# A change to a kernel

A Trainium2 kernel in raw Bass. Each change is traced through the code before it is run; then its result is given, and at the end why.

## The inputs

From the reference program:

~~~python
kernel_name = 'mk_conv_seq_d4_conv_nhwc512_r4_6b8c22'
~~~

The reference program's inputs, by name, type and shape:

~~~text
x: float32 [8, 16, 16, 128]
L0_conv_gn_gamma: float32 [128]
L0_conv_gn_beta: float32 [128]
L0_conv_wq: float32 [128, 128]
L0_conv_bq: float32 [128]
L0_conv_wk: float32 [128, 128]
L0_conv_bk: float32 [128]
L0_conv_wv: float32 [128, 128]
L0_conv_bv: float32 [128]
L1_conv_Wq: float32 [128, 16]
L1_conv_bq: float32 [16]
L1_conv_Wk: float32 [128, 16]
L1_conv_bk: float32 [16]
L1_conv_Wv: float32 [128, 128]
L1_conv_bv: float32 [128]
L1_conv_gamma: float32 [1]
L2_conv_Wb: float32 [128, 16]
L2_conv_Wc: float32 [128, 16]
L2_conv_Wd: float32 [128, 128]
L2_conv_gamma: float32 [1]
L3_conv_w_q: float32 [128, 128]
L3_conv_b_q: float32 [128]
L3_conv_w_k: float32 [128, 128]
L3_conv_b_k: float32 [128]
L3_conv_w_v: float32 [128, 128]
L3_conv_b_v: float32 [128]
L3_conv_w_o: float32 [128, 128]
L3_conv_b_o: float32 [128]
~~~

## The kernel

This version passes the check below. Parts that the changes do not touch are left out, as marked.

~~~python
import numpy as np
import concourse.bass as bass
from concourse import mybir
from contextlib import ExitStack
IMAGES, SIDE, C = 8, 16, 128
TOK = SIDE * SIDE
TILES = TOK // 128
GROUPS = 16
GN_EPS = 1e-3
DQK = C // 8
HEADS, DH = 8, 16
PSIDE = SIDE // 2
PTOK = PSIDE * PSIDE
HKEY = PTOK // HEADS
KEYS = HKEY * HEADS
STRIPS, STRIP = 4, 32
HALVES = HEADS // STRIPS
HTOK = TOK // HEADS
PAIRS = HEADS // 2
BANKS = 8
BLK_ROWS = 128 // SIDE
HALF = IMAGES // 2
BIG = float(2 ** 100)
PARTS = 3
def constants():
    n = np.full(PSIDE, 3.0)
    n[-1] = 2.0
    f = {"ident": np.eye(128), "group_avg": np.kron(np.eye(GROUPS), np.full((C // GROUPS,) * 2, GROUPS / C)),
         "inv_count": np.broadcast_to((1.0 / np.outer(n, n)).reshape(1, PTOK), (128, PTOK))}
    left, right = np.zeros((128, 128)), np.zeros((128, 128))
    rows = np.kron(np.eye(BLK_ROWS), np.ones((1, SIDE)))
    left[:BLK_ROWS], left[BLK_ROWS] = rows, 1.0
    right[:BLK_ROWS], right[BLK_ROWS] = rows * BIG, -BIG
    chunk = np.zeros((128, HEADS * 2 * PTOK))
    for part in range(PARTS):
        chunk[STRIP * part:STRIP * part + HEADS] = np.kron(np.eye(HEADS), np.ones((1, 2 * PTOK)))
    b = {"mask_left": left, "mask_right": right, "chunk_of": chunk}
    return {k: v.astype(np.float32) for k, v in f.items()}, {k: v.astype(np.float32) for k, v in b.items()}
def arrange(i):
    def column(v):
        out = np.zeros((128, 1), np.float32)
        out[:v.shape[0], 0] = v
        return out
    def everywhere(v):
        return np.broadcast_to(v.reshape(1, -1), (128, v.size))
    def strips(w):
        out = np.zeros((w.shape[0], HEADS, STRIP), np.float32)
        out[:, :, 0:DH] = w.reshape(-1, HEADS, DH)
        return out.reshape(w.shape[0], HALVES * 128)
    def pair(k, v):
        both = np.stack([k.reshape(-1, HEADS, DH), v.reshape(-1, HEADS, DH)], axis=2)
        return np.repeat(both[:, :, None], STRIPS, axis=2)
# ... lines 53 to 57 left out
    bkv3 = np.zeros((128, 128), np.float32)
    for part in range(PARTS):
        bkv3[STRIP * part:STRIP * part + HEADS] = pair(i["L3_conv_b_k"], i["L3_conv_b_v"]).reshape(HEADS, 128)
    return [
        {"w0q": i["L0_conv_wq"], "w0k": i["L0_conv_wk"], "w0v": i["L0_conv_wv"],
         "gn_gamma": column(i["L0_conv_gn_gamma"]), "gn_beta": column(i["L0_conv_gn_beta"]),
         "bq0": column(i["L0_conv_bq"]), "bk0": column(i["L0_conv_bk"]), "bv0": column(i["L0_conv_bv"]),
         "bq1": column(i["L1_conv_bq"]), "bk1": column(i["L1_conv_bk"]), "bv1": column(i["L1_conv_bv"]),
         "gamma1": everywhere(i["L1_conv_gamma"]), "gamma2": everywhere(i["L2_conv_gamma"]), "bq3": bq3.T},
        {"w1qk": qk1, "w1v": i["L1_conv_Wv"], "w2qk_turned": turned2, "w2v": i["L2_conv_Wd"]},
        {"w3q": strips(i["L3_conv_w_q"]), "w3o": i["L3_conv_w_o"], "bo3": everywhere(i["L3_conv_b_o"]), "bkv3": bkv3,
         "w3kv": pair(i["L3_conv_w_k"], i["L3_conv_w_v"]).reshape(128, HEADS * 128)},
    ]
def build(nc, x, packs, out):
    f32, bf16 = mybir.dt.float32, mybir.dt.bfloat16
    ALU, ACT, AX = mybir.AluOpType, mybir.ActivationFunctionType, mybir.AxisListType
    x_v = x.rearrange("b (t a) w c -> (a w) b t c", t=TILES)
    out_v = out.rearrange("b (t a) w c -> b (a w) t c", t=TILES)
    ctx = ExitStack()
    with ctx:
        def sb(name, shape, dt=f32):
            return ctx.enter_context(nc.sbuf_tensor(name, shape, dt))
        def sem(name):
            return ctx.enter_context(nc.semaphore(name))
        CONST_F, CONST_B, W0, W12, W3 = range(5)
        packed = [sb(f"packed{n}", [128, ap.shape[1]], bf16 if n == CONST_B else f32) for n, (ap, _) in enumerate(packs)]
        part = {name: packed[n][:, a:b] for n, (_, where) in enumerate(packs) for name, (a, b) in where.items()}
        ident, group_avg, inv_count = part["ident"], part["group_avg"], part["inv_count"]
        mask_l, mask_r = part["mask_left"][0:BLK_ROWS + 1, :], part["mask_right"][0:BLK_ROWS + 1, :]
        chunk_of = part["chunk_of"][0:STRIP * PARTS, :]
        bkv3 = part["bkv3"][0:STRIP * PARTS, :]
# ... lines 89 to 91 left out
        x_in = [x_all[:, g] for g in range(IMAGES)]
        xT = [sb(f"xT{g}", [128, TOK]) for g in range(IMAGES)]
        qT = [sb(f"qT{g}", [128, 2, TOK]) for g in range(IMAGES)]
# ... lines 95 to 100 left out
        stats = sb("stats", [128, IMAGES, 2, 3])
        means = sb("means", [128, IMAGES])
        spread = sb("spread", [128, IMAGES, 2])
        scale_gn, shift_gn = sb("scale_gn", [128, IMAGES]), sb("shift_gn", [128, IMAGES])
        var_gn, neg_half = sb("var_gn", [128, IMAGES]), sb("neg_half", [128, HALF])
        warm = sb("warm", [128, 1])
        poolT = [sb(f"poolT{i}", [128, 2, PSIDE, PSIDE]) for i in range(IMAGES // 2)]
        kdiag = [sb(f"kdiag{i}", [128, STRIPS, 2 * HEADS * KEYS]) for i in range(IMAGES // 2)]
        vdiag = [sb(f"vdiag{i}", [128, 2 * HEADS, 2, DH + 1]) for i in range(IMAGES // 2)]
        q2v = [probT[g][:, 1, :] for g in range(IMAGES)]
        poolW = [prob[g][:, 0, 0:SIDE * PSIDE].rearrange("p (h w) -> p h w", w=PSIDE) for g in range(IMAGES)]
        o_tok, oT, y = v, [qT[g][:, 0, :] for g in range(IMAGES)], x_in
        bank = [ctx.enter_context(nc.psum_tensor(f"bank{b}", [128, 512], f32)) for b in range(BANKS)]
        steps = [("norm", 0, 0), ("qk", 0, 4), ("v", 0, 4), ("scores", 0, 4), ("scale", 0, 3), ("probT", 0, 3), ("o", 0, 3)]
        for layer in (1, 2):
            steps += [("qkv", layer, 3), ("scores", layer, 3), ("scale", layer, 2), ("probT", layer, 3), ("o", layer, 2)]
        steps += [("pool", 3, 0), ("kv", 3, 3), ("q", 3, 1), ("vd", 3, 2), ("scores3", 3, 1), ("probT3", 3, 4), ("pv", 3, 3),
                  ("oT", 3, 3), ("y", 3, 2)]
        due, start = [], 0
        for n, (kind, layer, distance) in enumerate(steps):
            start += distance
            for g in range(IMAGES):
                if kind not in ("kv", "vd"):
                    due.append((start + g, -n, kind, layer, g))
                elif g % 2:
                    due.append((start + g, -n, kind, layer, g - 1))
        sequence = [task[2:] for task in sorted(due)]
        sequence.insert(sequence.index(("qkv", 1, 0)), ("setup", 1, 0))
        sequence.insert(sequence.index(("scores", 2, 0)), ("setup", 2, 0))
        order = [("xT", 0, 0), ("xT", 0, 2)]
        order += [("group mean", 0, 0), ("xT", 0, 4), ("group var", 0, 0), ("xT", 0, 6)]
        order += [("group mean", 0, HALF), ("group var", 0, HALF), ("w2g", 2, 0)]
        parts_of = {"kv": ("kv0", "kv1"), "scores3": ("scores0", "scores1"), "probT3": ("probT0", "probT1"),
                    "norm": (), "scale": (), "pool": (), "setup": ()}
        for step, layer, g in sequence:
            order += [(kind, layer, g) for kind in parts_of.get(step, (step,))]
        place = {tile: n for n, tile in enumerate(order)}
        filled = [sem(f"filled{b}") for b in range(BANKS)]
        drained = [sem(f"drained{b}") for b in range(BANKS)]
        def psum(kind, layer, g=0):
            return bank[place[kind, layer, g] % BANKS]
        def filled_by(kind, layer, g=0):
            return filled[place[kind, layer, g] % BANKS], 1
        def drained_by(kind, layer, g=0):
            return drained[place[kind, layer, g] % BANKS], 1
        def count(kind, layer, g=0):
            return place[kind, layer, g] // BANKS + 1
        def wait_filled(eng, kind, layer, g=0):
            eng.wait_ge(filled[place[kind, layer, g] % BANKS], count(kind, layer, g))
        def wait_drained(eng, kind, layer, g=0):
            eng.wait_ge(drained[place[kind, layer, g] % BANKS], count(kind, layer, g))
        def view(ap, n):
            return ap.rearrange("p (n f) -> p n f", n=n)
        s_packed = [sem(f"packed_loaded{n}") for n in range(len(packs))]
        s_x = [sem(f"x_loaded{g}") for g in range(IMAGES)]
        s_y = sem("y_stored")
        s_half, s_zero, s_ones, s_bkv = sem("half_set"), sem("zeros_set"), sem("ones_set"), sem("kv_bias_step")
        s_gated, s_bias = sem("gates_applied"), sem("biases_scaled")
        s_norm, s_moments, s_rstd, s_factors, s_normed = (sem(n) for n in (
            "norm_step", "channel_moments", "inverse_deviations", "norm_factors", "x_normed"))
        s_qk1 = sem("qk1_ready")
        s_max, s_inv, s_scaled0, s_scaled1 = (sem(n) for n in ("max_ready", "inv_ready", "prob0_scaled", "prob1_scaled"))
        s_pool = sem("pool_step")
        s_strips, s_max3, s_exp3, s_inv3 = sem("kdiag_strips"), sem("max3_ready"), sem("exp3_ready"), sem("inv3_ready")
        def nth(step, layer, g):
            return [(s, l, n) for s, l, n in sequence if s == step].index((step, layer, g)) + 1
        def keys_of(layer):
            return 128 if layer == 1 else TOK
        def kv_strip(g, k, b):
            at, half = slice(STRIP * b, STRIP * b + STRIP), HEADS // 2
            to = kdiag[g // 2][at, b, :].rearrange("p (j c m) -> p c j m", c=HEADS, m=HKEY)[:, half * k:half * k + half, :, :]
            return to, psum(f"kv{k}", 3, g)[at, :].rearrange("p (c j m) -> p c j m", c=half, m=HKEY)
        POOL_STEPS = 5
        KV_BIAS_STEPS = 1 + PARTS * (PARTS - 1)
        DVE_STRIPS = 2
        EARLY, LATE = 2, 2
        block = ctx.enter_context(nc.Block())
        def clear_kdiag(eng, g):
            at = slice(g % 2 * HEADS * KEYS, (g % 2 + 1) * HEADS * KEYS)
            eng.memset(kdiag[g // 2][:, :, at], 0.0).then_inc(s_zero, 1)
        @block.sync
        def _(sp):
            for g in range(0, IMAGES, 4):
                sp.dma_start(x_all[:, g:g + 2], x_v[:, g:g + 2]).then_inc(s_x[g], 16)
            sp.dma_start(packed[W12][:, :], packs[W12][0]).then_inc(s_packed[W12], 16)
            sp.dma_start(packed[CONST_B][:, :], packs[CONST_B][0]).then_inc(s_packed[CONST_B], 16)
            for g in range(IMAGES):
                wait_drained(sp, "y", 3, g)
                sp.dma_start(out_v[g], y[g][:, :, :]).then_inc(s_y, 16)
            sp.wait_ge(s_y, 16 * IMAGES)
        @block.gpsimd
        def _(pool):
            nc.gpsimd.memset(neg_half[:, :], -0.5).then_inc(s_half, 1)
            pool.wait_ge(s_half, 1)
            for g in range(EARLY, IMAGES - LATE):
                clear_kdiag(nc.gpsimd, g)
            for n in range(2):
                wait_drained(pool, "group var", 0, n * HALF)
                at = slice(n * HALF, (n + 1) * HALF)
                nc.gpsimd.tensor_tensor(var_gn[:, at], var_gn[:, at], neg_half[:, :], ALU.pow).then_inc(s_rstd, 1)
            pool.wait_ge(s_packed[W12], 16)
            pool.wait_ge(s_packed[W0], 16)
            for w, gate in (("w1v", "gamma1"), ("w2v", "gamma2")):
                nc.gpsimd.tensor_scalar(part[w], part[w], part[gate], None, ALU.mult).then_inc(s_gated, 1)
            for step, layer, g in sequence:
                if step == "scale":
                    pool.wait_ge(s_inv, nth("scale", layer, g))
                    p = prob[g][:, 1, 0:keys_of(layer)]
                    nc.gpsimd.tensor_tensor(p, p, inv[g][:, 1, 0:1].broadcast_to([128, keys_of(layer)]), ALU.mult)\
                        .then_inc(s_scaled1, 1)
                if step == "setup" and layer == 1:
                    for late in range(IMAGES - LATE, IMAGES):
                        clear_kdiag(nc.gpsimd, late)
                    for i in range(IMAGES // 2):
                        nc.gpsimd.memset(vdiag[i][:, :, :, :], 0.0).then_inc(s_zero, 1)
                if step == "pool":
                    wait_drained(pool, "o", 2, g)
                    xi = xT[g][:, :].rearrange("p (h w) -> p h w", w=SIDE)
                    w, p = poolW[g], poolT[g // 2][:, g % 2, :, :]
                    first = g * POOL_STEPS
                    nc.gpsimd.tensor_tensor(w[:, :, :], xi[:, :, 0::2], xi[:, :, 1::2], ALU.add).then_inc(s_pool, 1)
                    pool.wait_ge(s_pool, first + 1)
                    nc.gpsimd.tensor_tensor(w[:, :, 0:PSIDE - 1], w[:, :, 0:PSIDE - 1], xi[:, :, 2::2], ALU.add)\
                        .then_inc(s_pool, 1)
                    pool.wait_ge(s_pool, first + 2)
                    nc.gpsimd.tensor_tensor(p, w[:, 0::2, :], w[:, 1::2, :], ALU.add).then_inc(s_pool, 1)
                    pool.wait_ge(s_pool, first + 3)
                    nc.gpsimd.tensor_tensor(p[:, 0:PSIDE - 1, :], p[:, 0:PSIDE - 1, :], w[:, 2::2, :], ALU.add).then_inc(s_pool, 1)
                    pool.wait_ge(s_pool, first + 4)
                    nc.gpsimd.tensor_tensor(p, p, view(inv_count, PSIDE), ALU.mult).then_inc(s_pool, 1)
        @block.scalar
        def _(act):
            act.dma_start(packed[CONST_F][:, :], packs[CONST_F][0]).then_inc(s_packed[CONST_F], 16)
            for g in range(2, IMAGES, 4):
                act.dma_start(x_all[:, g:g + 2], x_v[:, g:g + 2]).then_inc(s_x[g], 16)
            act.dma_start(packed[W0][:, :], packs[W0][0]).then_inc(s_packed[W0], 16)
            act.dma_start(packed[W3][:, :], packs[W3][0]).then_inc(s_packed[W3], 16)
            def normalise(g):
                wait_filled(act, "xT", 0, g - g % 2)
                act.wait_ge(s_factors, g // HALF + 1)
                last = nc.scalar.activation(xT[g][:, :], view(psum("xT", 0, g - g % 2)[:, :], 2)[:, g % 2, :], ACT.Identity,
                                            bias=shift_gn[:, g:g + 1], scale=scale_gn[:, g:g + 1])
                last.then_inc(*(drained_by("xT", 0, g - 1) if g % 2 else (s_normed, 1)))
            def values(layer, g):
                kind = "v" if layer == 0 else "qkv"
                wait_filled(act, kind, layer, g)
                ps = psum(kind, layer, g)
                if layer == 0:
                    last = nc.scalar.activation(v[g][:, :, :], view(ps[:, 0:TOK], TILES), ACT.Copy)
                elif layer == 1:
                    act.wait_ge(s_qk1, g + 1)
                    last = nc.scalar.activation(v[g][:, :, :], view(ps[:, TOK:], TILES), ACT.Copy)
                else:
                    last = nc.scalar.activation(q2v[g], ps[:, :], ACT.Copy)
                last.then_inc(*drained_by(kind, layer, g))
            def exponentials(layer, g):
                keys = keys_of(layer)
                act.wait_ge(s_max, nth("scores", layer, g))
                for t in range(TILES):
                    last = nc.scalar.activation(prob[g][:, t, 0:keys], psum("scores", layer, g)[:, keys * t:keys * t + keys],
                                                ACT.Exp, bias=negmax[g][:, t, 0:1], accum_out=total[g][:, t:t + 1])
                last.then_inc(*drained_by("scores", layer, g))
            def kv_strips(g):
                for k in range(2):
                    wait_filled(act, f"kv{k}", 3, g)
                    for b in range(DVE_STRIPS, STRIPS):
                        if b == STRIPS - 1:
                            act.wait_ge(s_strips, g + k + 1)
                        last = nc.scalar.activation(*kv_strip(g, k, b), ACT.Copy)
                    last.then_inc(*drained_by(f"kv{k}", 3, g))
            def queries3(g):
                wait_filled(act, "q", 3, g)
                for a in range(HALVES):
                    last = nc.scalar.activation(qT[g][:, a, :], psum("q", 3, g)[:, TOK * a:TOK * a + TOK], ACT.Identity,
                                                bias=part["bq3"][:, a:a + 1], scale=float(DH) ** -0.5)
                last.then_inc(*drained_by("q", 3, g))
            def values3(g):
                wait_filled(act, "vd", 3, g)
                ps = psum("vd", 3, g)[:, 0:2 * PAIRS * STRIP].rearrange("p (i e) -> p i e", e=STRIP)
                vd = vdiag[g // 2][:, :, :, :].rearrange("p (i two) c e -> p i two c e", two=2)
                for c2 in range(2):
                    for odd in range(2):
                        last = nc.scalar.activation(vd[KEYS * c2:KEYS * c2 + KEYS, :, odd, c2, 0:DH],
                                                    ps[KEYS * odd:KEYS * odd + KEYS, :, DH:], ACT.Copy)
                last.then_inc(*drained_by("vd", 3, g))
            act.wait_ge(s_packed[CONST_F], 16)
            nc.scalar.activation(warm[:, :], ident[:, 0:1], ACT.Exp)
            for step, layer, g in sequence:
# ... lines 289 to 294 left out
                if step == "probT":
                    wait_filled(act, "probT", layer, g)
                    keys = TILES * keys_of(layer)
                    nc.scalar.activation(probT[g][:, 0, 0:keys], psum("probT", layer, g)[:, 0:keys], ACT.Copy)\
                        .then_inc(*drained_by("probT", layer, g))
                if step == "kv":
                    if g == 0:
                        act.wait_ge(s_zero, IMAGES + IMAGES // 2)
                    kv_strips(g)
                if step == "q":
                    if g == 0:
                        act.wait_ge(s_bias, 2)
                    queries3(g)
                if step == "vd":
                    values3(g)
                if step == "scores3":
                    for t in range(TILES):
                        wait_drained(act, f"scores{t}", 3, g)
                        nc.scalar.activation(prob[g][:, t, :], prob[g][:, t, :], ACT.Exp).then_inc(s_exp3, 1)
                if step == "probT3":
                    for t in range(TILES):
                        wait_filled(act, f"probT{t}", 3, g)
                        nc.scalar.activation(probT[g][:, t, :], psum(f"probT{t}", 3, g)[:, :], ACT.Copy)\
                            .then_inc(*drained_by(f"probT{t}", 3, g))
                if step == "oT":
                    wait_filled(act, "oT", 3, g)
                    nc.scalar.activation(oT[g], psum("oT", 3, g)[:, 0:TOK], ACT.Copy).then_inc(*drained_by("oT", 3, g))
        @block.vector
        def _(dve):
            steps = [0]
            def link(ins):
                ins.then_inc(s_norm, 1)
                steps[0] += 1
                dve.wait_ge(s_norm, steps[0])
            def moments(g):
                wait_filled(dve, "xT", 0, g - g % 2)
                nc.vector.bn_stats(stats[:, g, :, :], view(psum("xT", 0, g - g % 2)[:, :], 2)[:, g % 2, :]).then_inc(s_moments, 1)
            def deviations(g):
                at = slice(g, g + HALF)
                wait_filled(dve, "group mean", 0, g)
                link(nc.vector.tensor_scalar(means[:, at], psum("group mean", 0, g)[:, 0:HALF], 0.5, None, ALU.mult))
                link(nc.vector.tensor_tensor(spread[:, at, :], stats[:, at, :, 1],
                                             means[:, at].unsqueeze(2).broadcast_to([128, HALF, 2]), ALU.subtract))
                link(nc.vector.tensor_tensor(spread[:, at, :], spread[:, at, :], spread[:, at, :], ALU.mult))
                nc.vector.scalar_tensor_tensor(out=spread[:, at, :], in0=stats[:, at, :, 2], scalar=2.0 / TOK, in1=spread[:, at, :],
                                               op0=ALU.mult, op1=ALU.add).then_inc(*drained_by("group mean", 0, g))
            def variances(g):
                at = slice(g, g + HALF)
                wait_filled(dve, "group var", 0, g)
                nc.vector.tensor_scalar(var_gn[:, at], psum("group var", 0, g)[:, 0:HALF], 0.5, GN_EPS, ALU.mult, ALU.add)\
                    .then_inc(*drained_by("group var", 0, g))
            def factors(g):
                at = slice(g, g + HALF)
                dve.wait_ge(s_packed[W0], 16)
                dve.wait_ge(s_rstd, g // HALF + 1)
                link(nc.vector.tensor_scalar(scale_gn[:, at], var_gn[:, at], part["gn_gamma"], None, ALU.mult))
                link(nc.vector.tensor_tensor(means[:, at], means[:, at], scale_gn[:, at], ALU.mult))
                nc.vector.tensor_scalar(shift_gn[:, at], means[:, at], -1.0, part["gn_beta"], ALU.mult, ALU.add).then_inc(s_factors, 1)
            def prepare():
                nc.vector.tensor_scalar(part["bv1"], part["bv1"], part["gamma1"], None, ALU.mult).then_inc(s_bias, 1)
                nc.vector.tensor_scalar(part["bq3"], part["bq3"], float(DH) ** -0.5, None, ALU.mult).then_inc(s_bias, 1)
                dve.wait_ge(s_packed[W3], 16)
                nc.vector.tensor_copy(bkv3_parts[:, :], bkv3).then_inc(s_bkv, 1)
                done = 1
                for k in range(1, PARTS):
                    for at in (slice(STRIP * p, STRIP * p + STRIP) for p in range(k, PARTS)):
                        dve.wait_ge(s_bkv, done)
                        nc.vector.tensor_tensor(bkv3[at], bkv3[at], bkv3_parts[at, :], ALU.subtract).then_inc(s_bkv, 1)
                        dve.wait_ge(s_bkv, done + 1)
                        nc.vector.tensor_copy(bkv3_parts[at, :], bkv3[at]).then_inc(s_bkv, 1)
                        done += 2
                assert done == KV_BIAS_STEPS
                dve.wait_ge(s_bias, 2)
            def ones():
                dve.wait_ge(s_zero, IMAGES + IMAGES // 2)
                for i in range(IMAGES // 2):
                    for c2 in range(2):
                        nc.vector.memset(vdiag[i][KEYS * c2:KEYS * c2 + KEYS, :, c2, DH:DH + 1], 1.0).then_inc(s_ones, 1)
            def queries_keys(layer, g):
                if layer == 0:
                    wait_filled(dve, "qk", 0, g)
                    ps = psum("qk", 0, g)
                    nc.vector.tensor_scalar(qT[g][:, 0, :], ps[:, 0:TOK], part["bq0"], float(C) ** -0.5, ALU.add, ALU.mult)
                    nc.vector.tensor_scalar(qT[g][:, 1, :], ps[:, TOK:], part["bk0"], None, ALU.add).then_inc(*drained_by("qk", 0, g))
                if layer == 1:
                    wait_filled(dve, "qkv", 1, g)
                    ps = psum("qkv", 1, g)
                    nc.vector.tensor_scalar(qT[g][0:DQK, 0, :], ps[0:DQK, 0:TOK], part["bq1"][0:DQK], 0.0, ALU.add, ALU.max)
                    nc.vector.tensor_scalar(qT[g][0:DQK, 1, :], ps[STRIP:STRIP + DQK, 0:TOK], part["bk1"][0:DQK], 0.0,
                                            ALU.add, ALU.max).then_inc(s_qk1, 1)
            def maxima(layer, g):
                wait_filled(dve, "scores", layer, g)
                nc.vector.tensor_reduce(out=negmax[g][:, :, 0], in_=view(psum("scores", layer, g)[:, 0:TILES * keys_of(layer)], TILES),
                                        op=ALU.max, axis=AX.X, negate=True).then_inc(s_max, 1)
            def scale_prob(layer, g):
                wait_drained(dve, "scores", layer, g)
                nc.vector.reciprocal(inv[g][:, :, 0], total[g][:, :]).then_inc(s_inv, 1)
                dve.wait_ge(s_inv, nth("scale", layer, g))
                p = prob[g][:, 0, 0:keys_of(layer)]
                nc.vector.tensor_scalar(p, p, inv[g][:, 0, 0:1], None, ALU.mult).then_inc(s_scaled0, 1)
            def update(layer, g):
                wait_filled(dve, "o", layer, g)
                ps = psum("o", layer, g)[:, 0:TOK]
                if layer < 2:
                    last = nc.vector.scalar_tensor_tensor(out=xT[g][:, :], in0=ps, scalar=part[("bv0", "bv1")[layer]],
                                                          in1=xT[g][:, :], op0=ALU.add, op1=ALU.add)
                else:
                    last = nc.vector.tensor_tensor(xT[g][:, :], ps, xT[g][:, :], ALU.add)
                last.then_inc(*drained_by("o", layer, g))
            def scores3(g, t):
                wait_filled(dve, f"scores{t}", 3, g)
                s3 = view(psum(f"scores{t}", 3, g)[:, :], HEADS)
                nc.vector.tensor_reduce(out=negmax[g][:, t, :], in_=s3, op=ALU.max, axis=AX.X, negate=True).then_inc(s_max3, 1)
                dve.wait_ge(s_max3, TILES * g + t + 1)
                nc.vector.tensor_tensor(view(prob[g][:, t, :], HEADS), s3,
                                        negmax[g][:, t, :].unsqueeze(2).broadcast_to([128, HEADS, KEYS]), ALU.add)\
                    .then_inc(*drained_by(f"scores{t}", 3, g))
            def outputs3(g):
                wait_filled(dve, "pv", 3, g)
                pv = psum("pv", 3, g)[:, 0:TILES * HEADS * (DH + 1)].rearrange("p (c e) -> p c e", e=DH + 1)
                inv3 = inv[g][:, :, :].rearrange("p t c -> p (t c)")
                nc.vector.reciprocal(inv3, pv[:, :, DH]).then_inc(s_inv3, 1)
                dve.wait_ge(s_inv3, g + 1)
                nc.vector.tensor_tensor(o_tok[g][:, :, :].rearrange("p t (c d) -> p (t c) d", d=DH), pv[:, :, 0:DH],
                                        inv3.unsqueeze(2).broadcast_to([128, TILES * HEADS, DH]), ALU.mult)\
                    .then_inc(*drained_by("pv", 3, g))
# ... lines 421 to 433 left out
            factors(HALF)
            wait_filled(dve, "w2g", 2)
            nc.vector.tensor_copy(w2g[:, :], psum("w2g", 2)[:, 0:C]).then_inc(*drained_by("w2g", 2))
            for step, layer, g in sequence:
                if step in ("qk", "qkv"):
# ... lines 439 to 447 left out
                if step == "kv":
                    for k in range(2):
                        wait_filled(dve, f"kv{k}", 3, g)
                        for b in range(DVE_STRIPS):
                            last = nc.vector.tensor_copy(*kv_strip(g, k, b))
                        last.then_inc(s_strips, 1)
                if step == "scores3":
                    for t in range(TILES):
                        scores3(g, t)
                if step == "pv":
                    outputs3(g)
                if step == "y":
                    wait_filled(dve, "y", 3, g)
                    nc.vector.tensor_tensor(y[g][:, :, :], view(psum("y", 3, g)[:, 0:TOK], TILES),
                                            part["bo3"].unsqueeze(1).broadcast_to([128, TILES, C]), ALU.add)\
                        .then_inc(*drained_by("y", 3, g))
        @block.tensor
        def _(pe):
            mm, transpose = nc.tensor.matmul, nc.tensor.transpose
            def begin(kind, layer, g=0):
                b, n = place[kind, layer, g] % BANKS, count(kind, layer, g)
                if n > 1:
                    pe.wait_ge(drained[b], n - 1)
                return bank[b]
            def averages(kind, g, of):
                ps = begin(kind, 0, g)
                for half in range(2):
                    last = mm(ps[:, 0:HALF], group_avg, of[:, :, half], start=half == 0, stop=half == 1)
                last.then_inc(*filled_by(kind, 0, g))
            def project(layer, g):
                if layer == 0 and g % 2 == 0:
                    pe.wait_ge(s_normed, g // 2 + 1)
                elif layer == 0:
                    wait_drained(pe, "xT", 0, g - 1)
                else:
                    wait_drained(pe, "o", layer - 1, g)
                kind = ("qk", "qkv", "qkv")[layer]
                ps = begin(kind, layer, g)
                if layer == 0:
                    mm(ps[:, 0:TOK], part["w0q"], xT[g][:, :], start=True, stop=True)
                    mm(ps[:, TOK:], part["w0k"], xT[g][:, :], start=True, stop=True).then_inc(*filled_by(kind, layer, g))
                    return
                w, width = ((part["w1qk"], 2 * STRIP), (w2g[:, :], C))[layer - 1]
                mm(ps[0:width, 0:TOK], w, xT[g][:, :], start=True, stop=True)
                for t in range(TILES):
                    last = mm(ps[:, TOK + C * t:TOK + C * t + C], xT[g][:, 128 * t:128 * t + 128], part[("w1v", "w2v")[layer - 1]],
                              start=True, stop=True)
                last.then_inc(*filled_by(kind, layer, g))
            def values0(g):
                ps = begin("v", 0, g)
                for t in range(TILES):
                    last = mm(ps[:, C * t:C * t + C], xT[g][:, 128 * t:128 * t + 128], part["w0v"], start=True, stop=True)
                last.then_inc(*filled_by("v", 0, g))
            def score(layer, g):
                if layer == 1:
# ... lines 503 to 516 left out
            def turn_prob(layer, g):
                ps = begin("probT", layer, g)
                for t, scaled in enumerate((s_scaled0, s_scaled1)):
                    pe.wait_ge(scaled, nth("scale", layer, g))
                    for k in range(keys_of(layer) // 128):
                        last = transpose(ps[:, TOK * k + 128 * t:TOK * k + 128 * t + 128], prob[g][:, t, 128 * k:128 * k + 128], ident)
                last.then_inc(*filled_by("probT", layer, g))
            def apply(layer, g):
                wait_drained(pe, ("v", "qkv", "qkv")[layer], layer, g)
                wait_drained(pe, "probT", layer, g)
                vals = q2v[g][:, TOK:].rearrange("p (t c) -> p t c", c=C) if layer == 2 else v[g][:, :, :]
                ps = begin("o", layer, g)
                for k in range(TILES):
                    if layer == 1:
                        last = mm(ps[:, 128 * k:128 * k + 128], vals[:, k, :], probT[g][:, 0, 128 * k:128 * k + 128],
                                  start=True, stop=True)
                    else:
                        last = mm(ps[:, 0:TOK], vals[:, k, :], probT[g][:, 0, TOK * k:TOK * k + TOK], start=k == 0, stop=k == TILES - 1)
                last.then_inc(*filled_by("o", layer, g))
            def keys_values3(g):
                pe.wait_ge(s_pool, (g + 2) * POOL_STEPS)
                half = HEADS // 2
                for k in range(2):
                    ps = begin(f"kv{k}", 3, g)
                    mm(ps[:, :], bkv3_parts[:, :], chunk_of[:, 512 * k:512 * k + 512], start=True, stop=False, skip_group_check=True)
                    for c in range(half * k, half * k + half):
                        at = 128 * (c % half)
                        last = mm(ps[:, at:at + 2 * PTOK], part["w3kv"][:, 128 * c:128 * c + 128],
                                  poolT[g // 2][:, :, :, :].rearrange("p i h w -> p (i h w)"), start=False, stop=c % half == half - 1,
                                  skip_group_check=True)
                    last.then_inc(*filled_by(f"kv{k}", 3, g))
            def queries3(g):
                ps = begin("q", 3, g)
                for a in range(HALVES):
                    last = mm(ps[:, TOK * a:TOK * a + TOK], part["w3q"][:, 128 * a:128 * a + 128], xT[g][:, :], start=True, stop=True)
                last.then_inc(*filled_by("q", 3, g))
            def turn_values3(g):
                wait_drained(pe, "kv0", 3, g)
                wait_drained(pe, "kv1", 3, g)
                ps = begin("vd", 3, g)
                for i in range(2 * PAIRS):
                    last = transpose(ps[:, STRIP * i:STRIP * i + STRIP], kdiag[g // 2][0:STRIP, 0, 128 * i:128 * i + 128],
                                     ident[0:STRIP, 0:STRIP])
                last.then_inc(*filled_by("vd", 3, g))
            def score3(g, t):
                wait_drained(pe, "q", 3, g)
                ps = begin(f"scores{t}", 3, g)
                for a in range(HALVES):
                    for s in range(STRIPS):
                        j = STRIPS * t + s
                        key = KEYS * (HEADS * (g % 2) + j)
                        last = mm(view(ps[STRIP * s:STRIP * s + STRIP, TOK * a:TOK * a + TOK], STRIPS),
                                  qT[g][:, a, HTOK * j:HTOK * j + HTOK], kdiag[g // 2][:, :, key:key + KEYS], start=True, stop=True)
                last.then_inc(*filled_by(f"scores{t}", 3, g))
            def turn_prob3(g, t):
                pe.wait_ge(s_exp3, TILES * g + t + 1)
                ps = begin(f"probT{t}", 3, g)
                for p in range(PAIRS):
                    last = transpose(ps[:, 128 * p:128 * p + 128], prob[g][:, t, 128 * p:128 * p + 128], ident)
                last.then_inc(*filled_by(f"probT{t}", 3, g))
            def apply3(g):
                wait_drained(pe, "vd", 3, g - g % 2)
                ps = begin("pv", 3, g)
                for t in range(TILES):
                    wait_drained(pe, f"probT{t}", 3, g)
                    for p in range(PAIRS):
                        for s in range(STRIPS):
                            at = (t * PAIRS + p) * 2 * (DH + 1)
                            last = mm(ps[STRIP * s:STRIP * s + STRIP, at:at + 2 * (DH + 1)],
                                      probT[g][:, t, 128 * p + STRIP * s:128 * p + STRIP * s + STRIP],
                                      vdiag[g // 2][:, HEADS * (g % 2) + STRIPS * t + s, :, :].rearrange("p c e -> p (c e)"),
                                      start=True, stop=True)
                last.then_inc(*filled_by("pv", 3, g))
            def turn_output3(g):
                wait_drained(pe, "pv", 3, g)
                ps = begin("oT", 3, g)
                for t in range(TILES):
                    last = transpose(ps[:, 128 * t:128 * t + 128], o_tok[g][:, t, :], ident)
                last.then_inc(*filled_by("oT", 3, g))
            def out3(g):
                wait_drained(pe, "oT", 3, g)
                ps = begin("y", 3, g)
                for t in range(TILES):
                    mm(ps[:, C * t:C * t + C], oT[g][:, 128 * t:128 * t + 128], part["w3o"], start=True, stop=False)
                    last = mm(ps[:, C * t:C * t + C], xT[g][:, 128 * t:128 * t + 128], ident, start=False, stop=True)
                last.then_inc(*filled_by("y", 3, g))
            def turn_images(g):
                pe.wait_ge(s_x[g], 16)
                ps = begin("xT", 0, g)
                for n in range(2 * TILES):
                    last = transpose(ps[:, 128 * n:128 * n + 128], x_in[g + n // TILES][:, n % TILES, :], ident)
                last.then_inc(*filled_by("xT", 0, g))
            def group_means(g):
                pe.wait_ge(s_moments, g + HALF)
                averages("group mean", g, stats[:, g:g + HALF, :, 1])
            def group_variances(g):
                wait_drained(pe, "group mean", 0, g)
                averages("group var", g, spread[:, g:g + HALF, :])
            pe.wait_ge(s_packed[CONST_F], 16)
            turn_images(0)
            turn_images(2)
            group_means(0)
            turn_images(4)
            group_variances(0)
            turn_images(6)
            group_means(HALF)
            group_variances(HALF)
            pe.wait_ge(s_packed[W12], 16)
            turned = part["w2qk_turned"][0:DQK, :]
            mm(begin("w2g", 2)[:, 0:C], turned[:, 0:C], turned[:, C:], start=True, stop=True).then_inc(*filled_by("w2g", 2))
            pe.wait_ge(s_packed[W0], 16)
            for step, layer, g in sequence:
                if step in ("qk", "qkv"):
                    if step == "qkv" and g == 0:
# ... lines 631 to 635 left out
                if step == "scores":
                    if layer == 1 and g == 0:
                        pe.wait_ge(s_packed[CONST_B], 16)
                    score(layer, g)
                if step == "probT":
# ... lines 641 to 643 left out
                if step == "kv":
                    if g == 0:
                        pe.wait_ge(s_packed[W3], 16)
                        pe.wait_ge(s_bkv, KV_BIAS_STEPS)
                    keys_values3(g)
# ... lines 649 to 653 left out
                    for t in range(TILES):
                        score3(g, t)
                if step == "probT3":
                    for t in range(TILES):
                        turn_prob3(g, t)
                if step == "pv":
                    if g == 0:
                        pe.wait_ge(s_ones, IMAGES)
                    apply3(g)
                if step == "oT":
                    turn_output3(g)
                if step == "y":
                    out3(g)
def kernel(**inputs):
    import numpy as _np
    import ml_dtypes as _mld
    import concourse.bacc as _bacc
    from concourse import mybir as _mybir
    from concourse.bass_utils import run_bass_kernel_spmd as _run
# ... lines 673 to 677 left out
    for n, group in enumerate(groups):
        where, at = {}, 0
# ... lines 680 to 686 left out
        packs.append((nc.dram_tensor(f"in_pack{n}_dram", a.shape, _mybir.dt.from_np(a.dtype), kind="ExternalInput").ap(), where))
    x = nc.dram_tensor("in_x_dram", inputs["x"].shape, _mybir.dt.float32, kind="ExternalInput").ap()
    out = nc.dram_tensor("out_0_dram", (IMAGES, SIDE, SIDE, C), _mybir.dt.float32, kind="ExternalOutput").ap()
# ... lines 690 to 693 left out
~~~

## The check

Each version is built for the chip and then run in the instruction-level simulator with its race detector on. The run must end, and the outputs must be finite and agree with the reference within bounds. A version can fail by a data race, a semaphore race, a deadlock, NaN or inf, wrong values, a read of memory that it has not written, or a refusal by the build. The simulator fills memory that was never written with NaN and refuses most reads of bytes that still belong to an earlier tile.

## Change 1, to the kernel above

~~~diff
--- before.py
+++ after.py
@@ -25,7 +25,7 @@
 def constants():
     n = np.full(PSIDE, 3.0)
     n[-1] = 2.0
-    f = {"ident": np.eye(128), "group_avg": np.kron(np.eye(GROUPS), np.full((C // GROUPS,) * 2, GROUPS / C)),
+    f = {"ident": np.eye(128), "group_avg": np.kron(np.eye(GROUPS), np.full((C // GROUPS,) * 2, 0.5 * GROUPS / C)),
          "inv_count": np.broadcast_to((1.0 / np.outer(n, n)).reshape(1, PTOK), (128, PTOK))}
     left, right = np.zeros((128, 128)), np.zeros((128, 128))
     rows = np.kron(np.eye(BLK_ROWS), np.ones((1, SIDE)))
@@ -65,7 +65,7 @@
          "bq1": column(i["L1_conv_bq"]), "bk1": column(i["L1_conv_bk"]), "bv1": column(i["L1_conv_bv"]),
          "gamma1": everywhere(i["L1_conv_gamma"]), "gamma2": everywhere(i["L2_conv_gamma"]), "bq3": bq3.T},
         {"w1qk": qk1, "w1v": i["L1_conv_Wv"], "w2qk_turned": turned2, "w2v": i["L2_conv_Wd"]},
-        {"w3q": strips(i["L3_conv_w_q"]), "w3o": i["L3_conv_w_o"], "bo3": everywhere(i["L3_conv_b_o"]), "bkv3": bkv3,
+        {"w3q": strips(i["L3_conv_w_q"]), "w3o": i["L3_conv_w_o"], "bo3": column(i["L3_conv_b_o"]), "bkv3": bkv3,
          "w3kv": pair(i["L3_conv_w_k"], i["L3_conv_w_v"]).reshape(128, HEADS * 128)},
     ]
 def build(nc, x, packs, out):
@@ -109,13 +109,13 @@
         vdiag = [sb(f"vdiag{i}", [128, 2 * HEADS, 2, DH + 1]) for i in range(IMAGES // 2)]
         q2v = [probT[g][:, 1, :] for g in range(IMAGES)]
         poolW = [prob[g][:, 0, 0:SIDE * PSIDE].rearrange("p (h w) -> p h w", w=PSIDE) for g in range(IMAGES)]
-        o_tok, oT, y = v, [qT[g][:, 0, :] for g in range(IMAGES)], x_in
+        o_tok, oT, y, xb = v, [qT[g][:, 0, :] for g in range(IMAGES)], x_in, [qT[g][:, 1, :] for g in range(IMAGES)]
         bank = [ctx.enter_context(nc.psum_tensor(f"bank{b}", [128, 512], f32)) for b in range(BANKS)]
         steps = [("norm", 0, 0), ("qk", 0, 4), ("v", 0, 4), ("scores", 0, 4), ("scale", 0, 3), ("probT", 0, 3), ("o", 0, 3)]
         for layer in (1, 2):
             steps += [("qkv", layer, 3), ("scores", layer, 3), ("scale", layer, 2), ("probT", layer, 3), ("o", layer, 2)]
-        steps += [("pool", 3, 0), ("kv", 3, 3), ("q", 3, 1), ("vd", 3, 2), ("scores3", 3, 1), ("probT3", 3, 4), ("pv", 3, 3),
-                  ("oT", 3, 3), ("y", 3, 2)]
+        steps += [("pool", 3, 0), ("kv", 3, 3), ("q", 3, 1), ("vd", 3, 2), ("scores3", 3, 1), ("probT3", 3, 4), ("xb", 3, 0), ("pv", 3, 3),
+                  ("x", 3, 1), ("oT", 3, 2), ("y", 3, 2)]
         due, start = [], 0
         for n, (kind, layer, distance) in enumerate(steps):
             start += distance
@@ -128,10 +128,10 @@
         sequence.insert(sequence.index(("qkv", 1, 0)), ("setup", 1, 0))
         sequence.insert(sequence.index(("scores", 2, 0)), ("setup", 2, 0))
         order = [("xT", 0, 0), ("xT", 0, 2)]
-        order += [("group mean", 0, 0), ("xT", 0, 4), ("group var", 0, 0), ("xT", 0, 6)]
+        order += [("xT", 0, 4), ("group mean", 0, 0), ("xT", 0, 6), ("group var", 0, 0)]
         order += [("group mean", 0, HALF), ("group var", 0, HALF), ("w2g", 2, 0)]
         parts_of = {"kv": ("kv0", "kv1"), "scores3": ("scores0", "scores1"), "probT3": ("probT0", "probT1"),
-                    "norm": (), "scale": (), "pool": (), "setup": ()}
+                    "norm": (), "scale": (), "pool": (), "setup": (), "xb": ()}
         for step, layer, g in sequence:
             order += [(kind, layer, g) for kind in parts_of.get(step, (step,))]
         place = {tile: n for n, tile in enumerate(order)}
@@ -160,7 +160,7 @@
             "norm_step", "channel_moments", "inverse_deviations", "norm_factors", "x_normed"))
         s_qk1 = sem("qk1_ready")
         s_max, s_inv, s_scaled0, s_scaled1 = (sem(n) for n in ("max_ready", "inv_ready", "prob0_scaled", "prob1_scaled"))
-        s_pool = sem("pool_step")
+        s_pool, s_xb = sem("pool_step"), sem("output_bias_added")
         s_strips, s_max3, s_exp3, s_inv3 = sem("kdiag_strips"), sem("max3_ready"), sem("exp3_ready"), sem("inv3_ready")
         def nth(step, layer, g):
             return [(s, l, n) for s, l, n in sequence if s == step].index((step, layer, g)) + 1
@@ -213,6 +213,9 @@
                         clear_kdiag(nc.gpsimd, late)
                     for i in range(IMAGES // 2):
                         nc.gpsimd.memset(vdiag[i][:, :, :, :], 0.0).then_inc(s_zero, 1)
+                if step == "xb":
+                    wait_filled(pool, "scores1", 3, g)
+                    nc.gpsimd.tensor_scalar(xb[g], xT[g][:, :], part["bo3"], None, ALU.add).then_inc(s_xb, 1)
                 if step == "pool":
                     wait_drained(pool, "o", 2, g)
                     xi = xT[g][:, :].rearrange("p (h w) -> p h w", w=SIDE)
@@ -237,7 +240,7 @@
             act.dma_start(packed[W3][:, :], packs[W3][0]).then_inc(s_packed[W3], 16)
             def normalise(g):
                 wait_filled(act, "xT", 0, g - g % 2)
-                act.wait_ge(s_factors, g // HALF + 1)
+                act.wait_ge(s_factors, 2 * (g // HALF + 1))
                 last = nc.scalar.activation(xT[g][:, :], view(psum("xT", 0, g - g % 2)[:, :], 2)[:, g % 2, :], ACT.Identity,
                                             bias=shift_gn[:, g:g + 1], scale=scale_gn[:, g:g + 1])
                 last.then_inc(*(drained_by("xT", 0, g - 1) if g % 2 else (s_normed, 1)))
@@ -316,6 +319,9 @@
                         wait_filled(act, f"probT{t}", 3, g)
                         nc.scalar.activation(probT[g][:, t, :], psum(f"probT{t}", 3, g)[:, :], ACT.Copy)\
                             .then_inc(*drained_by(f"probT{t}", 3, g))
+                if step == "x":
+                    wait_filled(act, "x", 3, g)
+                    nc.scalar.activation(y[g], view(psum("x", 3, g)[:, 0:TOK], TILES), ACT.Copy).then_inc(*drained_by("x", 3, g))
                 if step == "oT":
                     wait_filled(act, "oT", 3, g)
                     nc.scalar.activation(oT[g], psum("oT", 3, g)[:, 0:TOK], ACT.Copy).then_inc(*drained_by("oT", 3, g))
@@ -331,25 +337,27 @@
                 nc.vector.bn_stats(stats[:, g, :, :], view(psum("xT", 0, g - g % 2)[:, :], 2)[:, g % 2, :]).then_inc(s_moments, 1)
             def deviations(g):
                 at = slice(g, g + HALF)
+                link(nc.vector.tensor_scalar(stats[:, at, :, 2], stats[:, at, :, 2], 2.0 / TOK, GN_EPS, ALU.mult, ALU.add))
                 wait_filled(dve, "group mean", 0, g)
-                link(nc.vector.tensor_scalar(means[:, at], psum("group mean", 0, g)[:, 0:HALF], 0.5, None, ALU.mult))
+                link(nc.vector.tensor_reduce(out=means[:, at], in_=psum("group mean", 0, g)[:, 0:2 * HALF].rearrange(
+                    "p (g h) -> p g h", h=2), op=ALU.add, axis=AX.X))
                 link(nc.vector.tensor_tensor(spread[:, at, :], stats[:, at, :, 1],
                                              means[:, at].unsqueeze(2).broadcast_to([128, HALF, 2]), ALU.subtract))
                 link(nc.vector.tensor_tensor(spread[:, at, :], spread[:, at, :], spread[:, at, :], ALU.mult))
-                nc.vector.scalar_tensor_tensor(out=spread[:, at, :], in0=stats[:, at, :, 2], scalar=2.0 / TOK, in1=spread[:, at, :],
-                                               op0=ALU.mult, op1=ALU.add).then_inc(*drained_by("group mean", 0, g))
+                nc.vector.tensor_tensor(spread[:, at, :], spread[:, at, :], stats[:, at, :, 2], ALU.add).then_inc(*drained_by("group mean", 0, g))
             def variances(g):
                 at = slice(g, g + HALF)
                 wait_filled(dve, "group var", 0, g)
-                nc.vector.tensor_scalar(var_gn[:, at], psum("group var", 0, g)[:, 0:HALF], 0.5, GN_EPS, ALU.mult, ALU.add)\
-                    .then_inc(*drained_by("group var", 0, g))
+                nc.vector.tensor_reduce(out=var_gn[:, at], in_=psum("group var", 0, g)[:, 0:2 * HALF].rearrange("p (g h) -> p g h", h=2),
+                                        op=ALU.add, axis=AX.X).then_inc(*drained_by("group var", 0, g))
+                dve.wait_ge(s_packed[W0], 16)
+                link(nc.vector.tensor_scalar(means[:, at], means[:, at], -1.0, part["gn_gamma"], ALU.mult, ALU.mult))
             def factors(g):
                 at = slice(g, g + HALF)
-                dve.wait_ge(s_packed[W0], 16)
                 dve.wait_ge(s_rstd, g // HALF + 1)
-                link(nc.vector.tensor_scalar(scale_gn[:, at], var_gn[:, at], part["gn_gamma"], None, ALU.mult))
-                link(nc.vector.tensor_tensor(means[:, at], means[:, at], scale_gn[:, at], ALU.mult))
-                nc.vector.tensor_scalar(shift_gn[:, at], means[:, at], -1.0, part["gn_beta"], ALU.mult, ALU.add).then_inc(s_factors, 1)
+                nc.vector.tensor_scalar(scale_gn[:, at], var_gn[:, at], part["gn_gamma"], None, ALU.mult).then_inc(s_factors, 1)
+                link(nc.vector.tensor_tensor(shift_gn[:, at], means[:, at], var_gn[:, at], ALU.mult))
+                nc.vector.tensor_scalar(shift_gn[:, at], shift_gn[:, at], part["gn_beta"], None, ALU.add).then_inc(s_factors, 1)
             def prepare():
                 nc.vector.tensor_scalar(part["bv1"], part["bv1"], part["gamma1"], None, ALU.mult).then_inc(s_bias, 1)
                 nc.vector.tensor_scalar(part["bq3"], part["bq3"], float(DH) ** -0.5, None, ALU.mult).then_inc(s_bias, 1)
@@ -458,8 +466,8 @@
                     outputs3(g)
                 if step == "y":
                     wait_filled(dve, "y", 3, g)
-                    nc.vector.tensor_tensor(y[g][:, :, :], view(psum("y", 3, g)[:, 0:TOK], TILES),
-                                            part["bo3"].unsqueeze(1).broadcast_to([128, TILES, C]), ALU.add)\
+                    wait_drained(dve, "x", 3, g)
+                    nc.vector.tensor_tensor(y[g], view(psum("y", 3, g)[:, 0:TOK], TILES), y[g], ALU.add)\
                         .then_inc(*drained_by("y", 3, g))
         @block.tensor
         def _(pe):
@@ -470,10 +478,7 @@
                     pe.wait_ge(drained[b], n - 1)
                 return bank[b]
             def averages(kind, g, of):
-                ps = begin(kind, 0, g)
-                for half in range(2):
-                    last = mm(ps[:, 0:HALF], group_avg, of[:, :, half], start=half == 0, stop=half == 1)
-                last.then_inc(*filled_by(kind, 0, g))
+                mm(begin(kind, 0, g)[:, 0:2 * HALF], group_avg, of, start=True, stop=True).then_inc(*filled_by(kind, 0, g))
             def project(layer, g):
                 if layer == 0 and g % 2 == 0:
                     pe.wait_ge(s_normed, g // 2 + 1)
@@ -593,12 +598,17 @@
                 for t in range(TILES):
                     last = transpose(ps[:, 128 * t:128 * t + 128], o_tok[g][:, t, :], ident)
                 last.then_inc(*filled_by("oT", 3, g))
+            def turn_back(g):
+                pe.wait_ge(s_xb, g + 1)
+                ps = begin("x", 3, g)
+                for t in range(TILES):
+                    last = transpose(ps[:, C * t:C * t + C], xb[g][:, 128 * t:128 * t + 128], ident)
+                last.then_inc(*filled_by("x", 3, g))
             def out3(g):
                 wait_drained(pe, "oT", 3, g)
                 ps = begin("y", 3, g)
                 for t in range(TILES):
-                    mm(ps[:, C * t:C * t + C], oT[g][:, 128 * t:128 * t + 128], part["w3o"], start=True, stop=False)
-                    last = mm(ps[:, C * t:C * t + C], xT[g][:, 128 * t:128 * t + 128], ident, start=False, stop=True)
+                    last = mm(ps[:, C * t:C * t + C], oT[g][:, 128 * t:128 * t + 128], part["w3o"], start=True, stop=True)
                 last.then_inc(*filled_by("y", 3, g))
             def turn_images(g):
                 pe.wait_ge(s_x[g], 16)
@@ -615,10 +625,10 @@
             pe.wait_ge(s_packed[CONST_F], 16)
             turn_images(0)
             turn_images(2)
+            turn_images(4)
             group_means(0)
-            turn_images(4)
+            turn_images(6)
             group_variances(0)
-            turn_images(6)
             group_means(HALF)
             group_variances(HALF)
             pe.wait_ge(s_packed[W12], 16)
@@ -660,6 +670,8 @@
                     if g == 0:
                         pe.wait_ge(s_ones, IMAGES)
                     apply3(g)
+                if step == "x":
+                    turn_back(g)
                 if step == "oT":
                     turn_output3(g)
                 if step == "y":
~~~

### Trace

1. The diff, hunk by hunk.
 - `group_avg` entries go from 1/8 to 1/16.
 - `bo3` becomes a [128,1] column of pack W3.
 - `xb[g]` is a new name for `qT[g][:, 1, :]`.
 - Steps `xb` (no PSUM tile) and `x` (one tile) are added, and `oT` goes from distance 3 to 1+2.
 - `order` puts xT 4 before group mean 0, and xT 6 before group var 0.
 - `s_xb` is added.
 - GpSimd gains the `xb` add, and ScalarE gains the copy of `x` into `y`.
 - `normalise` waits for twice the former `s_factors`.
 - `deviations`, `variances` and `factors` are rewritten over `stats`, `means`, `spread`, `var_gn`, `scale_gn` and `shift_gn`.
 - The `y` step adds into `y[g]`; `averages` is one matmul of 8 columns.
 - `turn_back` is added, `out3` loses the identity matmul, and the opening PE order follows `order`.

2. Scale of the group average. The old sum was 8 channels at 1/8, two halves accumulated, then 0.5. The new one has 8 channels at 1/16 and two columns added by `tensor_reduce`: 8·2/16 = 1. The epsilon enters each half's term as `2.0 / TOK, GN_EPS`, and the weights sum to 1, so it arrives as one GN_EPS. The printed arithmetic agrees with the old.

3. `averages`. Output `[:, 0:2 * HALF]` is [128,8]; the moving operand is [128,4,2], 8 elements in order image, half. The reduce reads `"p (g h) -> p g h", h=2`, the same order. The ranks differ, and the Trainium skill does not say how the builder compares them; the counts are equal. One start/stop matmul fills 8 columns, so no accumulation is left open.

4. Bank order at the start. Places are xT0=0, xT2=1, xT4=2, mean0=3, xT6=4, var0=5, mean4=6, var4=7, w2g=8. PE runs turn 0, turn 2, turn 4, means(0), turn 6, variances(0), means(4), variances(4), w2g: the same order. The first eight use banks 0 to 7 with no drain wait. w2g reuses bank 0 after `normalise(1)` has incremented its drained semaphore, as before. No cycle is visible in the printed lines.

5. `deviations(0)`, first instruction: `link(nc.vector.tensor_scalar(stats[:, at, :, 2], stats[:, at, :, 2], 2.0 / TOK, GN_EPS, ...))`. It reads and rewrites bytes that `bn_stats(stats[:, g, :, :], ...)` wrote for images 0 to 3. What makes VectorE wait for those writes? `moments` increments `s_moments`, and the only printed wait on it is PE's `pe.wait_ge(s_moments, g + HALF)`. Formerly every read of `stats` in `deviations` stood after `wait_filled(dve, "group mean", 0, g)`; since PE issues that matmul only at s_moments 4, the wait carried the completion of bn_stats 0 to 3 back to VectorE. The new instruction stands before that wait.

6. Could `link` close it? `link` increments `s_norm` and waits after the instruction, so it protects what follows, not what precedes. For half 0 no earlier link is printed. Could queue order close it? The Trainium skill's VectorE page says the drain between operations does not make a same-engine read-after-write safe, and that a semaphore is what the compiler expects; it reports stale reads of a just-written tail. The kernel itself follows that rule: `dve.wait_ge(s_inv, ...)` after `reciprocal`, `dve.wait_ge(s_max3, ...)` after the reduce.

7. Another route: a wait inside `moments` for a later image. `wait_filled(dve, "xT", 0, 4)` used to imply s_moments at 4, since PE ran `group_means(0)` before `turn_images(4)`. Now `turn_images(4)` and its fill come first, with no s_moments wait ahead, so even that path is cut if the hidden call order places image 4 before `deviations(0)`. xT 6 does follow group mean 0 on PE, so a call of `moments(6)` or `moments(7)` before `deviations(0)` would carry the order. Lines 421 to 433, holding these calls, are left out and unchanged; they had no printed need for a VectorE wait on s_moments. On the printed lines the write and the read of `stats[:, 0:4, :, 2]` stay unordered.

8. Is PE's concurrent read a second conflict? Group mean reads `stats[..., 1]` while VectorE writes `stats[..., 2]`. The elements are 4 bytes apart and disjoint, though interleaved with step 3; nothing orders them, but no byte is shared.

9. `factors`. `variances` links `means = -means*gamma` after W0 has landed. `factors` waits `s_rstd`, writes `scale_gn` (increment 1), links `shift_gn = means*var_gn`, then adds beta (increment 2). `normalise(0)` waits 2 and `normalise(4)` waits 4. The sign gives beta - mean*gamma*rstd, and the in-place `shift_gn` is held by the link.

10. `xb`. GpSimd waits scores1 filled for g; `score3` reads `qT[g][:, a, ...]` for a = 0 and 1 in scores0 then scores1, and matmuls complete in program order, so the last reader of `qT[g][:, 1]` is done. W3 has landed by then, since PE waited `s_packed[W3]` at the first kv. Operands are SBUF and a [128,1] scalar, legal on GpSimd. With pool at P, `pool` 7 falls at P+7 and `xb` 0 at P+11, so GpSimd does not block itself.

11. `x` and `y`. `turn_back(g)` waits `s_xb` g+1, each increment from one in-order queue. ScalarE copies the transpose [token, channel] into `y[g]`, whose former content was read only by the opening transposes. VectorE waits filled y and drained x before adding, and the store waits drained y. oT is `qT[g][:, 0]`, disjoint from xb. The dropped identity matmul is replaced by xT plus bias through this path, so the values agree.

12. Weighing. The tail change is closed, its riskiest access being the `xb` overwrite held by `wait_filled(pool, "scores1", 3, g)`. What remains is the early `stats` update moved ahead of the wait that ordered it against bn_stats. The forecast is a data race on `stats` in `deviations(0)`, with doubt only from the unseen call lines.

Verdict before the run: it fails with a data race (chance of passing: 22 in 100).

### Result

The version failed with a data race.

~~~text
RaceCondition: Single-core race (core 0)
READ(stats) without proper synchronization with prior op WRITE(stats) which is DVE instruction #3, but this READ is only synchronized with DVE instructions through #0.
Prior Instruction I-627 : DVE BNStats wait:S[filled0]>=1 out=[dt.float32@stats_set:[[48, 128], [1, 6]]] in=[dt.float32@bank0_set:[[512, 128], [1, 256]]]  update:S[channel_moments]++1
Current Instruction I-634 : DVE TensorScalarPtr out=[dt.float32@stats_set+2:[[48, 128], [3, 8]]] in=[dt.float32@stats_set+2:[[48, 128], [3, 8]], 0.0078125, 0.001] op0=AluOpType.mult reverse0=False op1=AluOpType.add reverse1=False apply_transpose=False is_tensor_scalar_addr=False is_scalar_tensor_tensor=False is_tensor_tensor_scan=False negate_second_output=False  update:S[norm_step]++1
~~~

## Trying a fix

Step 5 already found this. BNStats I-627 is DVE instruction #3, raising channel_moments; I-634 is the 0.0078125, 0.001 update placed before `wait_filled`, synchronized with DVE only through #0. VectorE must wait for `g + HALF` moments before either half's update.

~~~diff
--- before.py
+++ after.py
@@ -338,4 +338,5 @@
             def deviations(g):
                 at = slice(g, g + HALF)
+                dve.wait_ge(s_moments, g + HALF)
                 link(nc.vector.tensor_scalar(stats[:, at, :, 2], stats[:, at, :, 2], 2.0 / TOK, GN_EPS, ALU.mult, ALU.add))
                 wait_filled(dve, "group mean", 0, g)
~~~

The wait asks for 4 moments at g = 0 and 8 at `HALF`, the counts PE already needs before each group mean, so it adds no deadlock and orders every `bn_stats` of the half before the update. The update still precedes the wait for the mean. Remaining doubt is PE's simultaneous read of the interleaved, disjoint `stats` elements, or a later fault that the first one hid in the `xb` and `x` path. Chance of passing: 87 in 100.

The patched version passed the check.

The run confirms that `dve.wait_ge(s_moments, g + HALF)` removes the race without a deadlock, and nothing hidden appeared in the `xb` and `x` path; the patched version was not run on a chip. The patch cures the fault and gives up no part of the change: the update may still overlap PE's group mean. Placing the update after `wait_filled(dve, "group mean", 0, g)` would also order it, but would give up that overlap.

## Why change 1 failed

The deciding rule is that a same-engine read after write on VectorE needs a semaphore wait or an explicit drain between the two. The race detector applies it, and the Trainium skill's VectorE page gives the semaphore, with stale reads measured on trn2 without one. Before the change, `wait_filled(dve, "group mean", 0, g)` stood ahead of every read of `stats` in `deviations` and protected it. Other VectorE instructions between the pair can remove the stale read there; whether this pair reads stale on a chip was not tested.

The trace in hindsight. The forecast before the run of change 1 was right. Steps 5 and 6 decided it, and both hold.

Step 7 rested on the left-out call lines and kept open that a later image's `moments` might carry the order. The result settles that: synchronization reached only DVE instruction #0. The patched version settles step 3's doubt about operand ranks and bears out step 8 on PE reading element 1 beside the write of element 2, as far as the build and the simulator check them.

To carry over. When a new VectorE instruction is placed ahead of an existing wait, check whether that wait also carried the completion of earlier VectorE writes to the bytes it reads; program order on the engine does not replace it.
